# A change to a kernel

A Trainium2 kernel in raw Bass. Each change is traced through the code before it is run; then its result is given, and at the end why.

## The inputs

The reference program's inputs, by name, type and shape:

~~~text
x: float32 [128, 128, 256]
ctx_1024: float32 [128, 128, 256]
L0_attn_W_qkv: float32 [256, 768]
L0_attn_b_qkv: float32 [768]
L0_attn_W_proj: float32 [256, 256]
L0_attn_b_proj: float32 [256]
L0_xattn_Wi_w: float32 [8, 768]
L0_xattn_Wi_b: float32 [8]
L0_xattn_Wf_w: float32 [8, 768]
L0_xattn_Wf_b: float32 [8]
L0_xattn_gn_w: float32 [256]
L0_xattn_gn_b: float32 [256]
L0_ffn_W1: float32 [1024, 256]
L0_ffn_b1: float32 [1024]
L0_ffn_W2: float32 [256, 1024]
L0_ffn_b2: float32 [256]
L0_ffn_scale: float32 []
~~~

## The kernel

This version passes the check below. Parts that the changes do not touch are left out, as marked.

~~~python
from contextlib import ExitStack
import math
import numpy as np
import concourse.bass as bass
# ... lines 5 to 10 stand in the diff
P = 128
D = 256
S = 128
G = 4
N = G * S
KD = D // P
HID = 1024
KH = HID // P
HEADS = 8
HD = D // HEADS
R = 4
CB = 4
U = D // CB
EXTRA = CB * R
WD = D + EXTRA
# ... lines 26 to 32 left out
class Counter:
    def __init__(self, handle, per, base=0):
        self.h, self.per, self.base = handle, per, base
    def wait(self, eng, it, k):
        eng.wait_ge(self.h, it * self.per + (self.base + k))
class Chain(Counter):
    def start(self, it):
        self.it, self.k = it, 0
# ... lines 41 to 46 left out
def build(nc, x, ctx_in, W_qkv, b_qkv, W_proj, b_proj, Wi_w, Wi_b, Wf_w, Wf_b, gn_w, gn_b,
# ... lines 48 to 51 left out
    with ctx:
        def sb(name, shape, dt=F32):
            return ctx.enter_context(nc.sbuf_tensor(name, shape, dt))
# ... lines 55 to 57 left out
        def per_step(name, per, base=None):
            c = Counter(sem(name), per, 1 if base is None else base)
            if base is None:
                opened.append(c)
            return c
# ... lines 63 to 65 left out
        cq = sb("cq", [P, KD])
        wrow = sb("wrow", [P, D])
        c0 = sb("c0", [P, 1])
        cvp = sb("cvp", [P, D])
        gnw_b = sb("gnw_b", [P, D])
        gnb_b = sb("gnb_b", [P, D])
        b2_b = sb("b2_b", [P, D])
        sc_b = sb("sc_b", [P, 1])
# ... lines 74 to 82 stand in the diff
        sel_i = sb("sel_i", [P, 32])
        sel_f = sb("sel_f", [P, 32])
        sel_nf = sb("sel_nf", [P, 32])
# ... lines 86 to 92 stand in the diff
        dots = sb("dots", [P, G, D])
        rowterm = sb("rowterm", [P, G])
        sc = sb("sc", [P, N])
        band_a = sb("band_a", [P, N])
        band_b = sb("band_b", [P, N])
        y = sb("y", [P, N])
        nmx = sb("nmx", [P, G])
        probs = sb("probs", [P, N])
        psums = sb("psums", [P, G])
        rinv = sb("rinv", [P, G])
        PT = sb("PT", [P, N])
        pxT = sb("pxT", [P, KD, N])
        x2 = sb("x2", [P, G, D])
        xn2 = sb("xn2", [P, G, D])
        xn2T = sb("xn2T", [P, KD, N])
        qpad = sb("qpad", [P, KD, 4, N])
        ctxn = sb("ctxn", [P, G, D])
        ctxT = sb("ctxT", [P, KD, N])
        hmean = sb("hmean", [P, G * HEADS])
        vc = sb("vc", [P, G, D])
        xg = sb("xg", [P, G, D])
# ... lines 114 to 119 left out
        amr = sb("amr", [32, 2, P])
        am2 = sb("am2", [32, 2, P], BF16)
# ... lines 122 to 128 stand in the diff
        sq = sb("sq", [P, D])
        v32 = sb("v32", [P, G * HEADS])
# ... lines 131 to 135 left out
        Ng = sb("Ng", [P, G, D])
        x3 = sb("x3", [P, G, D])
# ... lines 138 to 146 stand in the diff
        hT = sb("hT", [P, KH, N])
        ot = sb("ot", [P, G, D])
# ... lines 149 to 158 left out
        TAB = [bank("TA"), bank("TB")]
        UAB = [bank("UA"), bank("UB")]
        DD = bank("DD")
        QQ = bank("QQ")
        PV = bank("PV")
        GT = bank("GT")
        UP = [QQ, DD] + UAB
        w1n = hT[:, 0:4, :].rearrange("p a b -> p (a b)").rearrange("p (k d) -> p k d", k=KH)
        w2n = hT[:, 4:8, :].rearrange("p a b -> p (a b)").rearrange("p (k h) -> p k h", k=KD)
# ... lines 168 to 170 left out
        wp = stage[:, 3072:3584].rearrange("p (k o) -> p k o", k=KD)
        bB = stage[:, 3584:4096].rearrange("p (w k n) -> p w k n", w=2, k=KD)
# ... lines 173 to 179 stand in the diff
        s_zero = sem("zeroed")
        s_idz = sem("ident_step")
        s_set_pe = sem("setup_pe")
        s_set_v = sem("setup_dve")
        s_pre_a = sem("first_log")
# ... lines 185 to 191 stand in the diff
        xn1T_mm = per_step("xn1T_mm", 2)
        ctxT_mm = per_step("ctxT_mm", 2)
        xn2T_mm = per_step("xn2T_mm", 2)
        qT_mm = per_step("qT_mm", 2)
        gate_mm = per_step("gate_mm", 1)
        xn3T_mm = per_step("xn3T_mm", 2)
        score_mm = per_step("score_mm", 1)
        gram_mm = per_step("gram_mm", 1)
        up_mm = per_step("up_mm", KH)
# ... lines 201 to 206 left out
        qk_mm = per_step("qk_mm", 2 * G)
        pv_mm = per_step("pv_mm", G)
        ht_mm = per_step("ht_mm", G)
        down_mm = per_step("down_mm", G)
        gsT_mm = per_step("gsT_mm", G)
        adapt_mm = per_step("adapt_mm", G)
        xn1T_ok = per_step("xn1T_ok", 2)
        ctxT_ok = per_step("ctxT_ok", 2)
# ... lines 215 to 223 stand in the diff
        em_ok = per_step("em_ok", 1)
        dexp_ok = per_step("dexp_ok", 2 * G)
# ... lines 226 to 231 left out
        ve_ok = [per_step("ve_ok0", 1, 1), per_step("ve_ok1", 1), per_step("ve_ok2", 1)]
        xn_ok = [per_step("xn1_ok", 1, 1), per_step("xn2_ok", 1), per_step("xn3_ok", 1)]
# ... lines 234 to 240 stand in the diff
        parts_ok = per_step("parts_ok", 1)
        md_ok = per_step("md_ok", 1)
        emT_ok = per_step("emT_ok", 1)
        gs_ok = per_step("gs_ok", G)
        c_ok = per_step("c_ok", 2 * G)
        x2_ok = per_step("x2_ok", G)
        hred_ok = per_step("hred_ok", G)
        harg_ok = per_step("harg_ok", 1)
        x3_ok = per_step("x3_ok", 1)
# ... lines 250 to 252 left out
        xg_ok = per_step("xg_ok", 1)
# ... lines 254 to 261 left out
        row = lambda a: a.rearrange("(o n) -> o n", o=1).broadcast_to([P, a.shape[0]])
        block = ctx.enter_context(nc.Block())
        @block.sync
        def _(sp):
            sp.wait_ge(s_zero, 1)
            for dst, src in (
                [(wn, W_qkv.rearrange("(k p) e -> p k e", p=P)),
                 (wp, W_proj.rearrange("(k p) o -> p k o", p=P)),
                 (bcol[:, :], b_qkv.rearrange("(n p) -> p n", p=P)),
                 (bp_b, row(b_proj)), (gnw_b[:, :], row(gn_w)), (gnb_b[:, :], row(gn_b)),
                 (b2_b[:, :], row(b2)), (sc_b[:, :], row(scale)),
                 (wg3[0:8, :], Wi_w), (wg3[8:16, :], Wf_w),
                 (w2n, W2.rearrange("(k p) h -> p k h", p=P))]
                + [(gbias[32 * b + 8 * t:32 * b + 8 * t + 8, 0:1], w.rearrange("(n o) -> n o", o=1))
                   for b in range(G) for t, w in enumerate((Wi_b, Wf_b))]
                + [(w1n[64 * (c % 2):64 * (c % 2) + 64, 2 * r + c // 2, :],
                    W1.rearrange("(r u c) d -> r c u d", r=R, c=CB)[r, c]) for r in range(R) for c in range(CB)]
                + [(b1c[64 * (c % 2):64 * (c % 2) + 64, 2 * r + c // 2:2 * r + c // 2 + 1],
                    b1.rearrange("(r u c o) -> r c u o", r=R, c=CB, o=1)[r, c]) for r in range(R) for c in range(CB)]
            ):
                sp.dma_start(dst, src, allow_slow_non_contiguous=True).then_inc(s_load, 16)
            sp.dma_start(xin[:, :, :], x_g[0]).then_inc(x_loaded.h, 16)
# ... lines 284 to 304 stand in the diff
                        sp.dma_start(Ev[r:R * CB:R, b, r * U:(r + 1) * U],
                                     xn3[9 + 2 * r:10 + 2 * r, b, :].rearrange("o (c u) -> o c u", c=CB))\
                          .then_inc(ev_loaded.h, 16)
                xn_ok[0].wait(sp, it, 0)
                xb_ok.wait(sp, it, 1)
                sp.dma_start(xin[:, :, :], x_g[nxt]).then_inc(x_loaded.h, 16)
                vc_ok.wait(sp, it, 1)
                ctxT_mm.wait(sp, it, 2)
                sp.dma_start(ctxn[:, :, :], c_g[cur]).then_inc(ctx_loaded.h, 16)
                ot_ok.wait(sp, it, G)
                sp.dma_start(o_g[f], ot[:, :, :]).then_inc(stored.h, 16)
            for it in range(2):
                step(it, min(it + 1, NG - 1), it, 0)
            with sp.Fori(2, NG - 1) as it:
# ... lines 319 to 321 left out
            x_loaded.wait(sp, STEPS, 0)
            ctx_loaded.wait(sp, STEPS, 0)
            stored.wait(sp, STEPS, 0)
        @block.gpsimd
# ... lines 326 to 332 stand in the diff
            pool.memset(ident[:, :], 0.0)
            pool.memset(sel_i[:, :], 0.0)
            pool.memset(ident_h[:, :], 0.0)
# ... lines 336 to 342 stand in the diff
                               base=0, pattern=[[-1, P]], channel_multiplier=1)
            for t, base, val in ((sel_i, 0, 1.0), (sel_f, -8, 1.0), (sel_nf, -8, -1.0)):
# ... lines 345 to 352 stand in the diff
                               base=0, pattern=[[1, P]], channel_multiplier=-1)
            pool.memset(onehot[:, 0:4, 0:1], 1.0)
            pool.memset(onehot[:, 4:8, 1:2], 1.0)
            pool.memset(ones[:, :], 1.0)
            pool.memset(lntau[:, :], LN_TAU).then_inc(s_zero, 1)
# ... lines 358 to 378 stand in the diff
                pool.tensor_tensor(vc[:, :, :].rearrange("p b (h d) -> p (b h) d", h=HEADS),
# ... lines 380 to 388 stand in the diff
                fill(it, 0)
                fill(it, 1)
                def weigh(b):
                    HT_ok.wait(pool, it, b + 1)
# ... lines 393 to 401 stand in the diff
            def ln_root(i, it):
                ve_ok[i].wait(act, it, 1)
                a.link(act, act.activation(lv[i][:, :], ve[i][:, :], ACT.Ln))
                act.activation(rs0[i][:, :], lv[i][:, :], ACT.Exp, scale=-0.5).then_inc(rs0_ok[i].h, 1)
# ... lines 406 to 409 left out
            act.activation(rs0[0][:, :], lv[0][:, :], ACT.Exp, scale=-0.5).then_inc(rs0_ok[0].h, 1)
            act.wait_ge(s_set_v, SETUP_V)
            with act.Fori(0, STEPS) as it:
                a.start(it)
                def evac(mm, ok, dst, free, bias=None):
                    for c in range(KD):
                        mm.wait(act, it, c + 1)
                        if c == 0:
                            for f in free:
                                f.wait(act, it, 0)
                        if bias is None:
                            ins = act.activation(dst[:, c, :], TAB[c][:, :], ACT.Copy)
                        else:
                            ins = act.activation(dst[:, c, :], TAB[c][:, :], ACT.Identity, bias=bias[:, c:c + 1])
                        ins.then_inc(ok.h, 1)
                evac(xn1T_mm, xn1T_ok, xn1T, [])
                evac(ctxT_mm, ctxT_ok, ctxT, [qk_mm])
# ... lines 427 to 434 stand in the diff
                act.activation(gabs[:, :], lsig[:, :], ACT.Ln, bias=1.0).then_inc(lnsig_ok.h, 1)
                act.preload_act_table(ACT.Gelu)
                score_mm.wait(act, it, 1)
                rowterm_ok.wait(act, it, 1)
                for b in range(G):
# ... lines 440 to 445 stand in the diff
                        .then_inc(h_ok.h, 1)
                act.preload_act_table_set(EXP_SET)
                def gsT_copy(b):
                    gsT_mm.wait(act, it, b + 1)
                    act.activation(gsT[0:EXTRA, :], GT[0:EXTRA, 0:S], ACT.Copy).then_inc(gsT_ok.h, 1)
# ... lines 451 to 457 stand in the diff
                    act.activation(HS[:, :], PV[:, 0:3 * P], ACT.Copy).then_inc(HS_ok.h, 1)
                def ht(b):
                    ht_mm.wait(act, it, b + 1)
                    if b == 0:
                        x3_ok.wait(act, it, 0)
                    act.activation(HT[:, b, :], PV[:, 0:3 * P], ACT.Copy).then_inc(HT_ok.h, 1)
# ... lines 464 to 468 left out
                for b in range(G):
                    ins = act.activation(probs[:, b * S:(b + 1) * S], y[:, b * S:(b + 1) * S], ACT.Exp,
                                         bias=nmx[:, b:b + 1], accum_out=psums[:, b:b + 1])
                ins.then_inc(probs_ok.h, 1)
                md_ok.wait(act, it, 1)
                act.activation(em[0:32, :], em[0:32, :], ACT.Exp, scale=-1.0, bias=lntau[0:32, :]).then_inc(em_ok.h, 1)
                PT_mm.wait(act, it, 1)
                act.activation(PT[:, :], TAB[1][:, :], ACT.Copy).then_inc(PT_ok.h, 1)
                dexp(0, 1)
                gsT_copy(0)
                for m in range(KD):
                    px_mm.wait(act, it, m + 1)
                    act.activation(pxT[:, m, :], TAB[m][:, :], ACT.Copy).then_inc(px_ok.h, 1)
# ... lines 482 to 501 left out
                act.activation(hrs0[:, :], htmp[:, :], ACT.Exp, scale=-0.5).then_inc(hrs0_ok.h, 1)
# ... lines 503 to 505 left out
        def _(dve):
            v = v_chain
            setup = [0]
            def done(ins):
                setup[0] += 1
                ins.then_inc(s_set_v, 1)
                dve.wait_ge(s_set_v, setup[0])
            def ln_stats(i, X, link, it, ok):
# ... lines 514 to 517 left out
                dve.tensor_tensor(mean[i][:, :], even[:, :, 1], odd[:, :, 1], ALU.add)
                dve.tensor_tensor(half_gap[i][:, :], even[:, :, 1], odd[:, :, 1], ALU.subtract)
                link(dve.tensor_tensor(ve[i][:, :], even[:, :, 2], odd[:, :, 2], ALU.add))
                dve.tensor_scalar(mean[i][:, :], mean[i][:, :], 0.5, None, ALU.mult)
                dve.tensor_scalar(ve[i][:, :], ve[i][:, :], 1.0 / D, EPS, ALU.mult, ALU.add)
                link(dve.scalar_tensor_tensor(half_gap[i][:, :], half_gap[i][:, :], 0.25, half_gap[i][:, :],
                                              ALU.mult, ALU.mult))
                dve.tensor_tensor(ve[i][:, :], ve[i][:, :], half_gap[i][:, :], ALU.add).then_inc(ve_ok[i].h, 1)
            def ln_apply(i, X, Xn, link):
                link(dve.tensor_tensor(nt[i][:, :], rs0[i][:, :], rs0[i][:, :], ALU.mult))
                link(dve.tensor_tensor(nt[i][:, :], nt[i][:, :], ve[i][:, :], ALU.mult))
                link(dve.tensor_scalar(nt[i][:, :], nt[i][:, :], -0.5, 1.5, ALU.mult, ALU.add))
                link(dve.tensor_tensor(rs[i][:, :], nt[i][:, :], rs0[i][:, :], ALU.mult))
                for b in range(G):
                    src, dst = X[:, b, :], Xn[:, b, :]
                    if i == 2:
                        src = src.rearrange("p (u c) -> p c u", c=CB)
                        dst = dst.rearrange("p (c u) -> p c u", c=CB)
                    ins = dve.tensor_scalar(dst, src, mean[i][:, b:b + 1], rs[i][:, b:b + 1], ALU.subtract, ALU.mult)
                ins.then_inc(xn_ok[i].h, 1)
            dve.wait_ge(x_loaded.h, 16)
            ln_stats(0, xin, done, 0, None)
            dve.wait_ge(rs0_ok[0].h, 1)
# ... lines 541 to 548 stand in the diff
            for i in range(4):
                done(dve.tensor_copy(
                    w1p[i].rearrange("p (q c u) -> p q c u", q=4, c=2),
                    w1n[:, 4 * (i % 2):4 * (i % 2) + 4, :].rearrange("p q (u c) -> p q c u", c=CB)
                    [:, :, 2 * (i // 2):2 * (i // 2) + 2, :]))
                done(dve.tensor_copy(
# ... lines 555 to 557 left out
            for w in range(3):
                n += 1
                dve.wait_ge(s_set_pe, n)
                done(dve.tensor_copy(wT[:, w, :, :].rearrange("p k d -> p (k d)"), TAB[w % 2][:, :]))
            for k in range(KD):
                n += 1
                dve.wait_ge(s_set_pe, n)
                done(dve.tensor_copy(A_w[:, k, :], UAB[k][:, 0:D]))
            for k in range(KD):
                n += 1
                dve.wait_ge(s_set_pe, n)
                done(dve.tensor_copy(Wvp[:, k, :], UAB[k][:, 0:D]))
            n += 1
            dve.wait_ge(s_set_pe, n)
            done(dve.tensor_scalar(wrow[:, :], DD[:, 0:D], SCALE, None, ALU.mult))
            done(dve.tensor_tensor(cvp[:, :], DD[:, D:2 * D], bp_b, ALU.add))
            done(dve.tensor_copy(cq[:, :], QQ[:, 0:KD]))
            done(dve.tensor_scalar(c0[:, :], QQ[:, KD:KD + 1], SCALE, None, ALU.mult))
            n += 1
            dve.wait_ge(s_set_pe, n)
            done(dve.tensor_copy(WgT[:, :, 0:16], PV[:, 0:64].rearrange("p (k n) -> p k n", k=4)))
# ... lines 579 to 591 stand in the diff
                v.start(it)
                link = lambda ins: v.link(dve, ins)
                x3_ok.wait(dve, it, 0)
                ln_stats(2, x3, link, it, None)
                ctx_loaded.wait(dve, it, 0)
                vc_ok.wait(dve, it, 0)
                link(dve.tensor_reduce(hmean[:, :], ctxn[:, :, :].rearrange("p b (h d) -> p (b h) d", h=HEADS),
                                       AX_X, ALU.add))
                dve.tensor_scalar(hmean[:, :], hmean[:, :], 1.0 / HD, None, ALU.mult).then_inc(hmean_ok.h, 1)
                rs0_ok[2].wait(dve, it, 1)
                e_loaded.wait(dve, it, 0)
                ev_loaded.wait(dve, it, 0)
                ln_apply(2, x3, xn3, link)
                for b in range(G):
                    ins = dve.tensor_tensor_reduce(dots[:, b, :], xn1[:, b, :], wrow[:, :], 1.0, 0.0, ALU.mult, ALU.add,
                                                   rowterm[:, b:b + 1])
                link(ins)
                sc_ok.wait(dve, it, 0)
# ... lines 610 to 618 stand in the diff
                   .then_inc(csum_ok.h, 1)
                sc_ok.wait(dve, it, 1)
                link(dve.tensor_scalar(band_a[:, :], sc[:, :], BANDS[0], 0.3, ALU.is_ge, ALU.mult))
                dve.tensor_scalar(band_b[:, :], sc[:, :], BANDS[3], None, ALU.is_gt)
                link(dve.scalar_tensor_tensor(band_a[:, :], sc[:, :], BANDS[1], band_a[:, :], ALU.is_ge, ALU.max))
                link(dve.scalar_tensor_tensor(band_b[:, :], sc[:, :], BANDS[2], band_b[:, :], ALU.is_gt, ALU.add))
                link(dve.scalar_tensor_tensor(band_a[:, :], band_b[:, :], 0.5, band_a[:, :], ALU.mult, ALU.add))
                link(dve.scalar_tensor_tensor(y[:, :], band_a[:, :], 0.1, sc[:, :], ALU.max, ALU.mult))
                link(dve.tensor_reduce(nmx[:, :], y[:, :].rearrange("p (b t) -> p b t", b=G), AX_X, ALU.max))
                dve.tensor_scalar(nmx[:, :], nmx[:, :], -1.0, None, ALU.mult).then_inc(y_ok.h, 1)
                sel_mm.wait(dve, it, 1)
                dve.tensor_copy(acs[:, :], GT[0:32, 0:2 * P]).then_inc(acs_ok.h, 1)
# ... lines 631 to 634 left out
                link(dve.tensor_tensor(em[0:32, :], am[:, 1, :], acs[:, P:2 * P], ALU.add))
                dve.tensor_scalar(em[0:32, :], em[0:32, :], -25.0, None, ALU.max).then_inc(md_ok.h, 1)
                link(dve.tensor_scalar(am[:, 1, :], am[:, 1, :], -1.0, None, ALU.mult))
                d_mm.wait(dve, it, 0)
                link(dve.tensor_copy(parts[0:32, :, :], am[:, :, :]))
                link(dve.tensor_tensor(amr[:, :, :], am[:, :, :], parts[0:32, :, :], ALU.subtract))
                link(dve.tensor_copy(am2[:, :, :], amr[:, :, :]))
                dve.tensor_copy(parts[32:64, :, :], am2[:, :, :])
                dve.tensor_tensor(parts[64:96, :, :], amr[:, :, :], am2[:, :, :], ALU.subtract)\
                   .then_inc(parts_ok.h, 1)
                def g_out(b):
                    down_mm.wait(dve, it, b + 1)
                    gsT_mm.wait(dve, it, b)
                    dve.tensor_scalar(gs[:, :], UAB[b % 2][:, D:WD], sc_b[:, 0:1], None, ALU.mult)\
                        .then_inc(gs_ok.h, 1)
                def o_out(b):
# ... lines 651 to 654 left out
                    dve.tensor_tensor(ot[:, b, :], UAB[b % 2][:, 0:D], xf[:, b, :], ALU.add).then_inc(ot_ok.h, 1)
                def weigh_qk(b, hf):
                    k = 2 * b + hf
                    dexp_ok.wait(dve, it, k + 1)
# ... lines 659 to 665 stand in the diff
                    cd = cden[:, 8 * b:8 * b + 8].rearrange("p (e g) -> p e g", e=2)
                    sums = HT[:, b, D:D + P].rearrange("p (g e) -> p e g", g=4)[:, 0:2, :]
                    link(dve.scalar_tensor_tensor(cd, sums, -1.0,
                                                  emT[:, 8 * b:8 * b + 8].rearrange("p (e g) -> p e g", e=2),
                                                  ALU.mult, ALU.max))
                    dve.tensor_tensor(cd, cd, sums, ALU.max)
                    sq_ok.wait(dve, it, b + 1)
                    dve.tensor_reduce(v32[:, 8 * b:8 * b + 8], sq[:, :].rearrange("p (h d) -> p h d", h=HEADS),
                                      AX_X, ALU.add).then_inc(hred_ok.h, 1)
                weigh_qk(0, 0)
                probs_ok.wait(dve, it, 1)
                link(dve.reciprocal(rinv[:, :], psums[:, :]))
# ... lines 678 to 680 left out
                dve.tensor_copy(emT[:, :], GT[:, 0:32]).then_inc(emT_ok.h, 1)
                emT_ok.wait(dve, it, 1)
                x_loaded.wait(dve, it, 16)
                ln_stats(0, xin, link, it, None)
# ... lines 685 to 688 left out
                ln_apply(0, xin, xn1, link)
                weigh_qk(1, 0)
                g_out(1)
                xb_ok.wait(dve, it, 1)
                xg_ok.wait(dve, it, 1)
# ... lines 694 to 700 stand in the diff
                x2_ok.wait(dve, it, G)
                ln_stats(1, x2, link, it, None)
                weigh_qk(2, 0)
                rs0_ok[1].wait(dve, it, 1)
                ln_apply(1, x2, xn2, link)
# ... lines 706 to 714 left out
                link(dve.tensor_scalar(cden[:, :], cden[:, :], TAU * 1e-6, CLAMP, ALU.add, ALU.min))
                link(dve.scalar_tensor_tensor(cden[:, :], cden[:, :], EPS, cden[:, :], ALU.mult, ALU.mult))
                dve.scalar_tensor_tensor(harg[:, :], v32[:, :], 1.0 / HD, cden[:, :], ALU.mult, ALU.add)\
# ... lines 718 to 721 left out
                link(dve.tensor_tensor(hrs[:, :], hrs0[:, :], hrs0[:, :], ALU.mult))
                link(dve.tensor_tensor(hrs[:, :], hrs[:, :], harg[:, :], ALU.mult))
                link(dve.tensor_scalar(hrs[:, :], hrs[:, :], -0.5, 1.5, ALU.mult, ALU.add))
                link(dve.tensor_tensor(hrs[:, :], hrs[:, :], hrs0[:, :], ALU.mult))
                ng_ok.wait(dve, it, G)
                xf_ok.wait(dve, it, 1)
                link(dve.tensor_tensor(x3[:, :, :].rearrange("p b (h d) -> p (b h) d", h=HEADS),
                                       Ng[:, :, :].rearrange("p b (h d) -> p (b h) d", h=HEADS),
                                       hrs[:, :].unsqueeze(2).broadcast_to([P, G * HEADS, HD]), ALU.mult))
                dve.tensor_tensor(x3[:, :, :], x3[:, :, :], xg[:, :, :], ALU.add).then_inc(x3_ok.h, 1)
# ... lines 732 to 734 left out
        def _(pe):
            def transposes(src, it, mm, waits):
                for c in range(KD):
                    for w, k in waits:
                        w.wait(pe, it, k)
                    for b in range(G):
                        ins = pe.transpose(TAB[c][:, b * S:(b + 1) * S], src[:, b, c * P:(c + 1) * P], ident[:, :])
# ... lines 742 to 744 left out
            for w in range(3):
                if w == 2:
                    pe.wait_ge(s_set_v, V_WT)
                for ec in range(KD):
                    for kd in range(KD):
                        ins = pe.transpose(TAB[w % 2][:, ec * D + kd * P:ec * D + kd * P + P],
                                           wn[:, kd, w * D + ec * P:w * D + ec * P + P], ident[:, :])
                ins.then_inc(s_set_pe, 1)
            pe.wait_ge(s_set_v, V_WT + 2)
            for k in range(KD):
                for ec in range(KD):
                    ins = pe.matmul(UAB[k][:, 0:D], wT[:, 0, ec, k * P:(k + 1) * P], wT[:, 1, ec, :],
                                    start=(ec == 0), stop=(ec == 1))
                ins.then_inc(s_set_pe, 1)
            for k in range(KD):
                pe.wait_ge(s_set_v, V_WT + 3 + k)
                for ec in range(KD):
                    ins = pe.matmul(UAB[k][:, 0:D], wT[:, 2, ec, k * P:(k + 1) * P], wp[:, ec, :],
                                    start=(ec == 0), stop=(ec == 1))
                ins.then_inc(s_set_pe, 1)
            for ec in range(KD):
                pe.matmul(DD[:, 0:D], bB[:, 0, ec, :], wT[:, 0, ec, :], start=(ec == 0), stop=(ec == 1))
            for ec in range(KD):
                pe.matmul(DD[:, D:2 * D], bB[:, 1, ec, :], wp[:, ec, :], start=(ec == 0), stop=(ec == 1))
            for m in range(KD):
                for ec in range(KD):
                    pe.matmul(QQ[:, m:m + 1], wT[:, 1, ec, m * P:(m + 1) * P], bcol[:, ec:ec + 1],
                              start=(ec == 0), stop=(ec == 1))
            for ec in range(KD):
                ins = pe.matmul(QQ[:, KD:KD + 1], bB[:, 0, ec, :], bcol[:, ec:ec + 1], start=(ec == 0), stop=(ec == 1))
            ins.then_inc(s_set_pe, 1)
            for k in range(4):
                src = wg3[0:16, k * P:(k + 1) * P] if k < 2 else wgn[0:16, (k - 2) * P:(k - 1) * P]
# ... lines 778 to 790 stand in the diff
                        ins = pe.transpose(TAB[i % 2][:, kk * D + oc * P:kk * D + oc * P + P], src, ident[:, :])
                ins.then_inc(s_set_pe, 1)
            pe.wait_ge(s_set_v, SETUP_V)
            with pe.Fori(0, STEPS) as it:
                transposes(xn1, it, xn1T_mm, [(xn_ok[0], 0), (x2_ok, 0)])
                ctx_loaded.wait(pe, it, 0)
                transposes(ctxn, it, ctxT_mm, [(xn1T_ok, 2)])
                xn_ok[1].wait(pe, it, 0)
                transposes(xn2, it, xn2T_mm, [(ctxT_ok, 2)])
                for m in range(KD):
                    xn2T_ok.wait(pe, it, m + 1)
                    for k in range(KD):
                        ins = pe.matmul(TAB[m][:, :], A_w[:, k, m * P:(m + 1) * P], xn1T[:, k, :],
                                        start=(k == 0), stop=(k == 1))
                    ins.then_inc(qT_mm.h, 1)
                gsT_ok.wait(pe, it, 0)
                for k in range(4):
                    src = xn2T if k < 2 else ctxT
                    for b in range(G):
                        ins = pe.matmul(GT[32 * b:32 * b + 32, 0:S], WgT[:, k, :], src[:, k % 2, b * S:(b + 1) * S],
                                        start=(k == 0), stop=(k == 3))
# ... lines 812 to 823 stand in the diff
                        ins = pe.matmul(TAB[0][:, b * S:(b + 1) * S], qT[:, k, b * S:(b + 1) * S],
                                        xn1T[:, k, b * S:(b + 1) * S], start=(k == 0), stop=(k == 1))
                ins.then_inc(score_mm.h, 1)
                def up(hc):
                    if hc == 0:
                        c_ok.wait(pe, it, 0)
                    elif hc == 1:
                        dexp_ok.wait(pe, it, 0)
                    elif hc == 2:
# ... lines 833 to 850 stand in the diff
                pe.matmul(GT[0:32, P:2 * P], sel_f[:, :], csum[:, :], start=True, stop=True).then_inc(sel_mm.h, 1)
                up(2)
# ... lines 853 to 855 left out
                for hc in range(4, KH):
                    up(hc)
                    up_adapter(hc - 2)
                up_adapter(KH - 2)
                up_adapter(KH - 1)
                def down(b):
                    fill_ok.wait(pe, it, b + 1)
                    if b < 2:
                        h_ok.wait(pe, it, KH)
# ... lines 865 to 871 stand in the diff
                    w.wait(pe, it, k)
                    gs_ok.wait(pe, it, b + 1)
                    pe.transpose(GT[0:EXTRA, 0:S], gs[:, :], ident[:, :]).then_inc(gsT_mm.h, 1)
                def adapt(b):
                    gsT_ok.wait(pe, it, b + 1)
                    if b == 0:
                        ev_loaded.wait(pe, it, R * G * 16)
                    pe.matmul(UAB[b % 2][:, 0:D], gsT[:, :], Ev[:, b, :], start=False, stop=True,
                              skip_group_check=True).then_inc(adapt_mm.h, 1)
                def decay(b, hf):
                    k = 2 * b + hf
                    dexp_ok.wait(pe, it, k)
# ... lines 884 to 894 stand in the diff
                    c_ok.wait(pe, it, 2 * b + hf)
                    if b == 0 and hf == 0:
                        qpad_loaded.wait(pe, it, 8 * 16)
                    pe.matmul(QQ[:, :], ctxT[:, hf, b * S:(b + 1) * S], qpad[:, hf, :, b * S:(b + 1) * S],
                              start=True, stop=True).then_inc(qk_mm.h, 1)
                def pv(b):
                    HT_ok.wait(pe, it, b)
                    c_ok.wait(pe, it, 2 * b + 2)
# ... lines 903 to 923 left out
                for b in range(G):
                    ins = pe.transpose(TAB[1][:, b * S:(b + 1) * S], probs[:, b * S:(b + 1) * S], ident[:, :])
# ... lines 926 to 931 left out
                for m in range(KD):
                    for b in range(G):
                        ins = pe.matmul(TAB[m][:, b * S:(b + 1) * S], xn1[:, b, m * P:(m + 1) * P],
                                        PT[:, b * S:(b + 1) * S], start=True, stop=True)
# ... lines 936 to 938 left out
                pe.transpose(GT[:, 0:P], em[:, :], ident[:, :]).then_inc(em_mm.h, 1)
# ... lines 940 to 945 left out
                for b in range(G):
                    for k in range(KD):
                        ins = pe.matmul(TAB[b // 2][:, (b % 2) * D:(b % 2) * D + D], pxT[:, k, b * S:(b + 1) * S],
# ... lines 949 to 972 left out
                adapt(2)
                down(3)
# ... lines 975 to 981 stand in the diff
    import concourse.bacc as bacc
    from concourse.bass_utils import run_bass_kernel_spmd
# ... lines 984 to 993 left out
        args.append(nc.dram_tensor(name, a.shape, mybir.dt.from_np(a.dtype), kind="ExternalInput").ap())
# ... lines 995 to 998 left out
~~~

## The check

Each version is built for the chip and then run in the instruction-level simulator with its race detector on. The run must end, and the outputs must be finite and agree with the reference within bounds. A version can fail by a data race, a semaphore race, a deadlock, NaN or inf, wrong values, a read of memory that it has not written, or a refusal by the build. The simulator fills memory that was never written with NaN and refuses most reads of bytes that still belong to an earlier tile.

## Change 1, to the kernel above

~~~diff
--- before.py
+++ after.py
@@ -5,6 +5,7 @@
 from concourse import mybir
 F32 = mybir.dt.float32
 BF16 = mybir.dt.bfloat16
+F32R = mybir.dt.float32r
 ACT = mybir.ActivationFunctionType
 ALU = mybir.AluOpType
 AX_X = mybir.AxisListType.X
@@ -74,9 +75,10 @@
         b1c = sb("b1c", [P, KH])
         WgT = sb("WgT", [P, 4, 32])
         gbias = sb("gbias", [P, 1])
-        W1T = sb("W1T", [P, KD, HID])
-        W2x = [sb(f"W2x{i}", [P, KH, WD]) for i in range(2)]
-        pick = sb("pick", [96, 32, P], BF16)
+        W1h = sb("W1h", [P, KD, HID], F32R)
+        W1l = sb("W1l", [P, KD, HID], F32R)
+        W2x = sb("W2x", [P, KH, WD])
+        pick = sb("pick", [96, 32], BF16)
         ident_h = sb("ident_h", [P, P], BF16)
         later = sb("later", [P, P], BF16)
         onehot = sb("onehot", [P, HEADS, 32])
@@ -86,7 +88,6 @@
         ones = sb("ones", [P, P])
         lntau = sb("lntau", [P, 1])
         xin = sb("xin", [P, G, D])
-        xb = sb("xb", [P, G, D])
         xn1 = sb("xn1", [P, G, D])
         xn1T = sb("xn1T", [P, KD, N])
         qT = sb("qT", [P, KD, N])
@@ -122,7 +123,7 @@
         parts = sb("parts", [96, 2, P], BF16)
         em = sb("em", [P, P])
         emT = sb("emT", [P, 32])
-        dx = [sb(f"dx{i}", [P, 4, P]) for i in range(2)]
+        dx = [qT[:, i, :] for i in range(2)]
         C = sb("C", [P, HEADS, P])
         HS = sb("HS", [P, 3 * P])
         HT = sb("HT", [P, G, 3 * P])
@@ -138,9 +139,12 @@
         xf = sb("xf", [P, G, D])
         xn3 = sb("xn3", [P, G, D])
         xn3T = sb("xn3T", [P, KD, N])
-        tg = sb("tg", [P, S])
-        Tt = sb("Tt", [P, N])
-        Et = sb("Et", [P, HID])
+        xn3h = sb("xn3h", [P, KD, N], F32R)
+        xn3l = sb("xn3l", [P, KD, N], F32R)
+        Z = sb("Z", [P, KD, G, 32])
+        Eraw = sb("Eraw", [G * R, HID])
+        Et = sb("Et", [P, HID], F32R)
+        Tt = sb("Tt", [P, N], F32R)
         Ev = sb("Ev", [P, G, D])
         gs = sb("gs", [P, EXTRA])
         gsT = sb("gsT", [P, S])
@@ -173,7 +177,7 @@
         bcol = sb("bcol", [P, 6])
         wgn = xn1T[:, 0, :].rearrange("p n -> p n")
         wg3 = xn2T[:, :, :].rearrange("p a b -> p (a b)")[0:16, 0:3 * D]
-        bp_b = dots[:, 0, :]
+        bp_b = sc[:, 0:D]
         w1p = [t[:, 2 * j:2 * j + 2, :].rearrange("p a b -> p (a b)") for t in (Ng, ot) for j in range(2)]
         w2p = [C[:, 4 * j:4 * j + 4, :].rearrange("p a b -> p (a b)") for j in range(2)] + [pxT[:, j, :] for j in range(2)]
         s_load = sem("weights_loaded")
@@ -185,7 +189,6 @@
         x_loaded = per_step("x_loaded", 16, 16)
         ctx_loaded = per_step("ctx_loaded", 16, 16)
         qpad_loaded = per_step("qpad_loaded", 8 * 16)
-        t_loaded = per_step("t_loaded", G * 16)
         e_loaded = per_step("e_loaded", R * 16)
         ev_loaded = per_step("ev_loaded", R * G * 16)
         stored = per_step("stored", 16)
@@ -215,9 +218,11 @@
         xn2T_ok = per_step("xn2T_ok", 2)
         qT_ok = per_step("qT_ok", 2)
         xn3T_ok = per_step("xn3T_ok", 2)
+        xn3h_ok = per_step("xn3h_ok", 2)
         sc_ok = per_step("sc_ok", 1)
         h_ok = per_step("h_ok", KH)
         lnsig_ok = per_step("lnsig_ok", 1)
+        adapter_ok = per_step("adapter_ok", 1)
         probs_ok = per_step("probs_ok", 1)
         PT_ok = per_step("PT_ok", 1)
         px_ok = per_step("px_ok", 2)
@@ -234,7 +239,10 @@
         rowterm_ok = per_step("rowterm_ok", 1)
         hmean_ok = per_step("hmean_ok", 1)
         gate_ok = per_step("gate_ok", 1)
-        tg_ok = per_step("tg_ok", 1)
+        z_ok = per_step("z_ok", 1)
+        xn3l_ok = per_step("xn3l_ok", 2)
+        e_ok = per_step("e_ok", 2)
+        t_ok = per_step("t_ok", 2)
         y_ok = per_step("y_ok", 1)
         csum_ok = per_step("csum_ok", 1)
         acs_ok = per_step("acs_ok", 1)
@@ -284,21 +292,20 @@
             sp.dma_start(ctxn[:, :, :], c_g[0]).then_inc(ctx_loaded.h, 16)
             sp.wait_ge(s_set_v, SETUP_V)
             def step(it, nxt, cur, f):
-                qk_mm.wait(sp, it, 0)
-                for c in range(KD):
-                    xn2T_ok.wait(sp, it, c + 1)
+                def q_rows(c):
                     for r in range(4):
                         sp.dma_start(qpad[32 * r:32 * r + 32, c, r, :], xn2T[32 * r:32 * r + 32, c, :])\
                           .then_inc(qpad_loaded.h, 16)
+                qk_mm.wait(sp, it, 0)
+                xn2T_ok.wait(sp, it, 1)
+                q_rows(0)
                 xn_ok[2].wait(sp, it, 1)
-                up_mm.wait(sp, it, 0)
+                adapter_ok.wait(sp, it, 0)
                 for r in range(R):
-                    sp.dma_start(Et[r:4 * G:R, r * D:(r + 1) * D],
-                                 xn3[1 + 2 * r:2 + 2 * r, :, :]).then_inc(e_loaded.h, 16)
-                tg_ok.wait(sp, it, 1)
-                for b in range(G):
-                    sp.dma_start(Tt[R * b:R * b + R, b * S:(b + 1) * S], tg[32 * b:32 * b + R, :])\
-                      .then_inc(t_loaded.h, 16)
+                    sp.dma_start(Eraw[r::R, r * D:(r + 1) * D], xn3[1 + 2 * r:2 + 2 * r, :, :])\
+                      .then_inc(e_loaded.h, 16)
+                xn2T_ok.wait(sp, it, 2)
+                q_rows(1)
                 adapt_mm.wait(sp, it, 0)
                 for r in range(R):
                     for b in range(G):
@@ -326,7 +333,7 @@
         def _(pool):
             for c in opened:
                 pool.sem_inc(c.h, 1)
-            for t in (x2, xn2, x3, xn3, ctxT, Tt, Et, Ev, gsT, em, W2x[0], W2x[1], WgT, gbias):
+            for t in (x2, xn2, x3, xn3, ctxT, Z, Tt, Eraw, Et, Ev, gsT, em, W2x, WgT, gbias):
                 flat = t[tuple([slice(None)] * len(t.shape))]
                 last = pool.memset(flat, 0.0)
             last.then_inc(s_idz, 1)
@@ -336,7 +343,7 @@
             pool.memset(later[:, :], 0.0)
             pool.memset(sel_f[:, :], 0.0)
             pool.memset(sel_nf[:, :], 0.0)
-            pool.memset(pick[:, :, :], 0.0)
+            pool.memset(pick[:, :], 0.0)
             pool.memset(onehot[:, :, :], 0.0).then_inc(s_idz, 1)
             pool.wait_ge(s_idz, 2)
             pool.affine_select(out=ident[:, :], in_=ident[:, :], compare_op=ALU.not_equal, fill=1.0,
@@ -345,8 +352,8 @@
                 v = t[:, :].rearrange("p (b h) -> p b h", b=G)
                 pool.affine_select(out=v, in_=v, compare_op=ALU.not_equal, fill=val, base=base,
                                    pattern=[[-32, G], [-1, 8]], channel_multiplier=1)
-            pool.affine_select(out=pick[0:32, :, :], in_=pick[0:32, :, :], compare_op=ALU.not_equal, fill=1.0,
-                               base=0, pattern=[[-1, 32], [0, P]], channel_multiplier=1)
+            pool.affine_select(out=pick[0:32, :], in_=pick[0:32, :], compare_op=ALU.not_equal, fill=1.0,
+                               base=0, pattern=[[-1, 32]], channel_multiplier=1)
             pool.affine_select(out=ident_h[:, :], in_=ident_h[:, :], compare_op=ALU.not_equal, fill=1.0,
                                base=0, pattern=[[-1, P]], channel_multiplier=1)
             pool.affine_select(out=later[:, :], in_=later[:, :], compare_op=ALU.is_ge, fill=-1e30,
@@ -358,21 +365,23 @@
             pool.wait_ge(s_load, 16 * LOADS)
             pool.wait_ge(s_set_v, SETUP_V)
             def fill(it, b):
-                if b >= 2:
-                    down_mm.wait(pool, it, b - 1)
-                else:
+                if b == 0:
                     xn3T_ok.wait(pool, it, 2)
-                    down_mm.wait(pool, it, 0)
-                w = W2x[b % 2]
+                down_mm.wait(pool, it, b)
                 for c in range(CB):
                     tokens = xn3T[:, :, b * S + 10:b * S + 10 + 2 * R:2]
-                    ins = pool.tensor_tensor(w[:, 2 * c:2 * c + 2, D + R * c:D + R * c + R], tokens,
+                    ins = pool.tensor_tensor(W2x[:, 2 * c:2 * c + 2, D + R * c:D + R * c + R], tokens,
                                              ones[:, 0:2 * R].rearrange("p (k r) -> p k r", k=2), ALU.mult)
                 ins.then_inc(fill_ok.h, 1)
             with pool.Fori(0, STEPS) as it:
+                x2_ok.wait(pool, it, 0)
+                x3_ok.wait(pool, it, 0)
+                pool.tensor_tensor(xg[:, :, :], x2[:, :, :], gnb_b[:, :].unsqueeze(1).broadcast_to([P, G, D]),
+                                   ALU.add).then_inc(xg_ok.h, 1)
                 x_loaded.wait(pool, it, 0)
-                x2_ok.wait(pool, it, 0)
-                pool.tensor_tensor(xb[:, :, :], xin[:, :, :], cvp[:, :].unsqueeze(1).broadcast_to([P, G, D]),
+                xn_ok[1].wait(pool, it, 0)
+                xg_ok.wait(pool, it, 1)
+                pool.tensor_tensor(x2[:, :, :], xin[:, :, :], cvp[:, :].unsqueeze(1).broadcast_to([P, G, D]),
                                    ALU.add).then_inc(xb_ok.h, 1)
                 hmean_ok.wait(pool, it, 1)
                 pv_mm.wait(pool, it, 0)
@@ -380,9 +389,6 @@
                                    ctxn[:, :, :].rearrange("p b (h d) -> p (b h) d", h=HEADS),
                                    hmean[:, :].unsqueeze(2).broadcast_to([P, G * HEADS, HD]),
                                    ALU.subtract).then_inc(vc_ok.h, 1)
-                x3_ok.wait(pool, it, 0)
-                pool.tensor_tensor(xg[:, :, :], x2[:, :, :], gnb_b[:, :].unsqueeze(1).broadcast_to([P, G, D]),
-                                   ALU.add).then_inc(xg_ok.h, 1)
                 ot_ok.wait(pool, it, 0)
                 pool.tensor_tensor(xf[:, :, :], x3[:, :, :], b2_b[:, :].unsqueeze(1).broadcast_to([P, G, D]),
                                    ALU.add).then_inc(xf_ok.h, 1)
@@ -393,9 +399,10 @@
                     pool.tensor_tensor(Ng[:, b, :], HT[:, b, 0:D], gnw_b[:, :], ALU.mult).then_inc(ng_ok.h, 1)
                 fill(it, 2)
                 weigh(0)
+                weigh(1)
+                weigh(2)
                 fill(it, 3)
-                for b in range(1, G):
-                    weigh(b)
+                weigh(3)
         @block.scalar
         def _(act):
             a = a_chain
@@ -427,8 +434,13 @@
                 qpad_loaded.wait(act, it, 0)
                 evac(xn2T_mm, xn2T_ok, xn2T, [])
                 ln_root(2, it)
-                evac(qT_mm, qT_ok, qT, [], bias=cq)
-                evac(xn3T_mm, xn3T_ok, xn3T, [down_mm])
+                evac(qT_mm, qT_ok, qT, [c_ok], bias=cq)
+                for c in range(KD):
+                    xn3T_mm.wait(act, it, c + 1)
+                    if c == 0:
+                        down_mm.wait(act, it, 0)
+                    act.activation(xn3T[:, c, :], TAB[c][:, :], ACT.Copy).then_inc(xn3T_ok.h, 1)
+                    act.activation(xn3h[:, c, :], TAB[c][:, :], ACT.Copy).then_inc(xn3h_ok.h, 1)
                 gate_ok.wait(act, it, 1)
                 a.link(act, act.activation(gabs[:, :], gate[:, :], ACT.Abs))
                 a.link(act, act.activation(lsig[:, :], gabs[:, :], ACT.Exp, scale=-1.0))
@@ -440,6 +452,14 @@
                     ins = act.activation(sc[:, b * S:(b + 1) * S], TAB[0][:, b * S:(b + 1) * S], ACT.Identity,
                                          bias=rowterm[:, b:b + 1], scale=SCALE)
                 ins.then_inc(sc_ok.h, 1)
+                e_ok.wait(act, it, 1)
+                act.activation(Et[64:80, :], Et[0:16, :].bitcast(F32), ACT.Copy)
+                e_ok.wait(act, it, 2)
+                act.activation(Et[96:112, :], Et[32:48, :].bitcast(F32), ACT.Copy)
+                t_ok.wait(act, it, 1)
+                act.activation(Tt[32:48, :], Tt[0:16, :].bitcast(F32), ACT.Copy)
+                t_ok.wait(act, it, 2)
+                act.activation(Tt[96:112, :], Tt[64:80, :].bitcast(F32), ACT.Copy).then_inc(adapter_ok.h, 1)
                 for hc in range(KH):
                     up_mm.wait(act, it, hc + 1)
                     act.activation(hT[:, hc, :], UP[hc % 4][:, :], ACT.Gelu, bias=b1c[:, hc:hc + 1])\
@@ -451,7 +471,7 @@
                 def dexp(b, hf):
                     d_mm.wait(act, it, 2 * b + hf + 1)
                     c_ok.wait(act, it, 2 * b + hf - 1) if 2 * b + hf >= 1 else c_ok.wait(act, it, 0)
-                    act.activation(dx[hf][:, :, :].rearrange("p h i -> p (h i)"), DD[:, :], ACT.Exp)\
+                    act.activation(dx[hf], DD[:, :], ACT.Exp)\
                         .then_inc(dexp_ok.h, 1)
                 def hs(b):
                     pv_mm.wait(act, it, b + 1)
@@ -541,8 +561,8 @@
             ln_apply(0, xin, xn1, done)
             dve.wait_ge(s_zero, 1)
             dve.wait_ge(s_load, 16 * LOADS)
-            done(dve.tensor_copy(pick[32:64, :, :], pick[0:32, :, :]))
-            done(dve.tensor_copy(pick[64:96, :, :], pick[0:32, :, :]))
+            done(dve.tensor_copy(pick[32:64, :], pick[0:32, :]))
+            done(dve.tensor_copy(pick[64:96, :], pick[0:32, :]))
             done(dve.tensor_copy(bB, bcol[:, 2:6].rearrange("p (w k) -> p w k", w=2).unsqueeze(3)
                                  .broadcast_to([P, 2, KD, P])))
             done(dve.tensor_tensor(wgn[0:16, 0:D], wg3[:, D:2 * D], wg3[:, 2 * D:3 * D], ALU.add))
@@ -579,13 +599,15 @@
             for i in range(4):
                 n += 1
                 dve.wait_ge(s_set_pe, n)
-                done(dve.tensor_copy(W1T[:, i // 2, (i % 2) * 512:(i % 2) * 512 + 512], TAB[i % 2][:, :]))
+                hi = W1h[:, i // 2, (i % 2) * 512:(i % 2) * 512 + 512]
+                done(dve.tensor_copy(hi, TAB[i % 2][:, :]))
+                done(dve.tensor_tensor(W1l[:, i // 2, (i % 2) * 512:(i % 2) * 512 + 512], TAB[i % 2][:, :],
+                                       hi.bitcast(F32), ALU.subtract))
             for i in range(4):
                 n += 1
                 dve.wait_ge(s_set_pe, n)
                 src = TAB[i % 2][:, :].rearrange("p (k o) -> p k o", k=2)
-                dve.tensor_copy(W2x[0][:, 2 * i:2 * i + 2, 0:D], src)
-                done(dve.tensor_copy(W2x[1][:, 2 * i:2 * i + 2, 0:D], src))
+                done(dve.tensor_copy(W2x[:, 2 * i:2 * i + 2, 0:D], src))
             done(dve.memset(stage, 0.0))
             assert setup[0] == SETUP_V, setup[0]
             with dve.Fori(0, STEPS) as it:
@@ -610,9 +632,26 @@
                 dve.tensor_scalar(rowterm[:, :], rowterm[:, :], c0[:, 0:1], None, ALU.add).then_inc(rowterm_ok.h, 1)
                 gate_mm.wait(dve, it, 1)
                 dve.tensor_scalar(gate[:, :], GT[:, 0:P], gbias[:, 0:1], None, ALU.add).then_inc(gate_ok.h, 1)
+                xn3T_ok.wait(dve, it, 2)
+                for b in range(G):
+                    ins = dve.tensor_copy(Z[:, :, b, R * b:R * b + R],
+                                          xn3T[:, :, b * S + 2:b * S + 2 + 2 * R:2])
+                ins.then_inc(z_ok.h, 1)
+                for c in range(KD):
+                    xn3h_ok.wait(dve, it, c + 1)
+                    dve.tensor_tensor(xn3l[:, c, :], xn3T[:, c, :], xn3h[:, c, :].bitcast(F32), ALU.subtract)\
+                       .then_inc(xn3l_ok.h, 1)
+                e_loaded.wait(dve, it, R * 16)
+                up_mm.wait(dve, it, 0)
+                dve.tensor_copy(Et[0:16, :], Eraw[:, :]).then_inc(e_ok.h, 1)
+                e_ok.wait(dve, it, 1)
+                dve.tensor_tensor(Et[32:48, :], Eraw[:, :], Et[0:16, :].bitcast(F32), ALU.subtract)\
+                   .then_inc(e_ok.h, 1)
                 gram_mm.wait(dve, it, 1)
-                t_loaded.wait(dve, it, 0)
-                dve.tensor_scalar(tg[:, :], GT[:, 0:P], sc_b[:, 0:1], None, ALU.mult).then_inc(tg_ok.h, 1)
+                dve.tensor_scalar(Tt[0:16, :], GT[0:16, :], sc_b[0:16, 0:1], None, ALU.mult).then_inc(t_ok.h, 1)
+                t_ok.wait(dve, it, 1)
+                dve.scalar_tensor_tensor(Tt[64:80, :], GT[0:16, :], sc_b[0:16, 0:1], Tt[0:16, :].bitcast(F32),
+                                         ALU.mult, ALU.subtract).then_inc(t_ok.h, 1)
                 lnsig_ok.wait(dve, it, 1)
                 link(dve.scalar_tensor_tensor(lsig[:, :], gate[:, :], 0.0, gabs[:, :], ALU.min, ALU.subtract))
                 dve.tensor_tensor_scan(csum[:, :], ones[:, :], lsig[:, :], 0.0, ALU.mult, ALU.add)\
@@ -659,7 +698,7 @@
                     qk_mm.wait(dve, it, k + 1)
                     pv_mm.wait(dve, it, b)
                     dve.tensor_tensor(C[:, 4 * hf:4 * hf + 4, :].rearrange("p h i -> p (h i)"),
-                                      dx[hf][:, :, :].rearrange("p h i -> p (h i)"), QQ[:, :], ALU.mult)\
+                                      dx[hf], QQ[:, :], ALU.mult)\
                         .then_inc(c_ok.h, 1)
                 def head_sums(b):
                     HT_ok.wait(dve, it, b + 1)
@@ -694,7 +733,7 @@
                 for b in range(G):
                     wv_mm.wait(dve, it, b // 2 + 1)
                     ins = dve.scalar_tensor_tensor(x2[:, b, :], TAB[b // 2][:, (b % 2) * D:(b % 2) * D + D],
-                                                   rinv[:, b:b + 1], xb[:, b, :], ALU.mult, ALU.add)
+                                                   rinv[:, b:b + 1], x2[:, b, :], ALU.mult, ALU.add)
                     ins.then_inc(x2_ok.h, 1)
                 head_sums(0)
                 weigh_qk(1, 1)
@@ -778,13 +817,13 @@
                 ins = pe.transpose(PV[:, 16 * k:16 * k + 16], src, ident[0:16, 0:16])
             ins.then_inc(s_set_pe, 1)
             for i in range(4):
-                pe.wait_ge(s_set_v, V_TAB + i)
+                pe.wait_ge(s_set_v, V_TAB + 2 * i)
                 for q in range(4):
                     src = w1p[i][:, q * P:(q + 1) * P]
                     ins = pe.transpose(TAB[i % 2][:, q * P:(q + 1) * P], src, ident[:, :])
                 ins.then_inc(s_set_pe, 1)
             for i in range(4):
-                pe.wait_ge(s_set_v, V_TAB + 4 + i)
+                pe.wait_ge(s_set_v, V_TAB + 8 + i)
                 for kk in range(2):
                     for oc in range(KD):
                         src = w2p[i][:, oc * D + kk * P:oc * D + kk * P + P]
@@ -812,12 +851,13 @@
                 ins.then_inc(gate_mm.h, 1)
                 xn_ok[2].wait(pe, it, 1)
                 transposes(xn3, it, xn3T_mm, [(qT_ok, 2)])
-                xn3T_ok.wait(pe, it, 2)
+                xn3h_ok.wait(pe, it, 2)
                 gate_ok.wait(pe, it, 1)
-                for k in range(KD):
-                    for b in range(G):
-                        ins = pe.matmul(GT[32 * b:32 * b + 32, 0:S], xn3T[:, k, b * S + 2:b * S + 66:2],
-                                        xn3T[:, k, b * S:(b + 1) * S], start=(k == 0), stop=(k == 1))
+                z_ok.wait(pe, it, 1)
+                for b in range(G):
+                    for k in range(KD):
+                        ins = pe.matmul(GT[0:32, b * S:(b + 1) * S], Z[:, k, b, :], xn3T[:, k, b * S:(b + 1) * S],
+                                        start=(k == 0), stop=(k == 1))
                 ins.then_inc(gram_mm.h, 1)
                 for b in range(G):
                     for k in range(KD):
@@ -833,18 +873,20 @@
                         ot_ok.wait(pe, it, 0)
                     elif hc >= 4:
                         h_ok.wait(pe, it, hc - 3)
-                    for k in range(KD):
-                        pe.matmul(UP[hc % 4][:, :], W1T[:, k, hc * P:(hc + 1) * P], xn3T[:, k, :],
-                                  start=(k == 0), stop=False)
+                    for w, xt in ((W1h, xn3h), (W1l, xn3h), (W1h, xn3l)):
+                        for k in range(KD):
+                            if hc == 0 and xt is xn3l:
+                                xn3l_ok.wait(pe, it, k + 1)
+                            pe.matmul(UP[hc % 4][:, :], w[:, k, hc * P:(hc + 1) * P], xt[:, k, :],
+                                      start=(w is W1h and xt is xn3h and k == 0), stop=False)
                 def up_adapter(hc):
                     if hc == 0:
-                        e_loaded.wait(pe, it, R * 16)
-                        t_loaded.wait(pe, it, G * 16)
+                        adapter_ok.wait(pe, it, 1)
                     pe.matmul(UP[hc % 4][:, :], Et[:, hc * P:(hc + 1) * P], Tt[:, :], start=False, stop=True)\
                       .then_inc(up_mm.h, 1)
                 up(0)
                 up(1)
-                tg_ok.wait(pe, it, 1)
+                t_ok.wait(pe, it, 2)
                 csum_ok.wait(pe, it, 1)
                 pe.matmul(GT[0:32, 0:P], sel_i[:, :], gate[:, :], start=True, stop=False)
                 pe.matmul(GT[0:32, 0:P], sel_nf[:, :], csum[:, :], start=False, stop=True)
@@ -865,7 +907,7 @@
                     else:
                         ot_ok.wait(pe, it, b - 1)
                     for k in range(KH):
-                        ins = pe.matmul(UAB[b % 2][:, 0:WD], hT[:, k, b * S:(b + 1) * S], W2x[b % 2][:, k, :],
+                        ins = pe.matmul(UAB[b % 2][:, 0:WD], hT[:, k, b * S:(b + 1) * S], W2x[:, k, :],
                                         start=(k == 0), stop=(k == KH - 1))
                     ins.then_inc(down_mm.h, 1)
                 def turn_g(b, w, k):
@@ -884,11 +926,12 @@
                     if k == 0:
                         parts_ok.wait(pe, it, 1)
                     h0 = HEADS * b + 4 * hf
-                    pe.matmul(DD[:, :], parts[:, 0, :], pick[:, h0:h0 + 4, :], start=True, stop=True)
+                    pe.matmul(DD[:, :], parts[:, 0, :], pick[:, h0:h0 + 4].unsqueeze(2).broadcast_to([96, 4, P]),
+                              start=True, stop=True)
                     pe.matmul(DD[:, :], ident_h[:, :], later[:, :].unsqueeze(1).broadcast_to([P, 4, P]),
                               start=False, stop=True, skip_group_check=True)
                     for h in range(4):
-                        ins = pe.matmul(DD[:, h * P:(h + 1) * P], pick[:, h0 + h, :], parts[:, 1, :],
+                        ins = pe.matmul(DD[:, h * P:(h + 1) * P], pick[:, h0 + h:h0 + h + 1].broadcast_to([96, P]), parts[:, 1, :],
                                         start=False, stop=True, skip_group_check=True)
                     ins.then_inc(d_mm.h, 1)
                 def qk(b, hf):
@@ -975,7 +1018,7 @@
                 turn_g(3, gsT_ok, 3)
                 adapt(3)
 LOADS = 11 + 8 + 16 + 16
-SETUP_V = 7 + 4 + 8 + 3 + 2 + 2 + 4 + 1 + 4 + 4 + 1
+SETUP_V = 7 + 4 + 8 + 3 + 2 + 2 + 4 + 1 + 8 + 4 + 1
 V_WT = 7 + 4 + 8 + 1
 V_TAB = 7 + 4 + 8 + 3 + 2 + 2 + 4 + 1
 def kernel(**inputs):
~~~

### Trace

1. The hunks in order.
   - F32R name added.
   - W1T becomes W1h/W1l (F32R); two W2x become one; pick shrinks to [96,32].
   - xb goes (its sum now lives in x2); dx aliases qT.
   - tg goes; xn3h, xn3l, Z and Eraw are new; Et and Tt become F32R.
   - bp_b moves from dots to sc.
   - t_loaded and tg_ok go; xn3h_ok, adapter_ok, z_ok, xn3l_ok, e_ok and t_ok come.
   - SP reorders the qpad DMAs and loads Eraw; Pool changes its memsets, pick, `fill`, the xg/xb order and `weigh`.
   - ACT evacuates xn3h and duplicates rows of Et and Tt; DVE builds the splits, Z, Et and Tt.
   - PE rewrites gram (bank GT), up, adapter, down and decay; setup counts change.

2. Space. Removed bytes per partition: W1T 8192, one W2x 8704, pick 8128, xb 4096, dx 4096, tg 512, total 33728. Added: W1h and W1l 16384, xn3h and xn3l 8192, Z 1024, Eraw 4096, total 29696. The total falls by 4032. Semaphores rise by four.

3. Setup counts. Each W1 trip now has two `done` calls: 8 in the sum, then 4 for W2x, and the constant reads `... + 8 + 4 + 1`. V_TAB is 31. PE's i=2 waits for 35, and the copy and subtraction of i=0 from TAB[0] end at 33. The first W2 transposes wait for 39, the end of all eight. `done` waits after the hi copy, so W1l reads finished bytes. bp_b in `sc[:, 0:D]` is read for cvp before ACT passes `act.wait_ge(s_set_v, SETUP_V)` and writes sc.

4. Can x2 hold both the sum and the result? On trip `it` Pool waits `x2_ok` (it,0) and `x3_ok` (it,0), reads the old x2 into xg, then waits `xn_ok[1]` (it,0) and `xg_ok` (it,1) before overwriting it. At it=0 the opening increments satisfy the base of 1 and x2 is zeroed. At it=5 `xn_ok[1]` needs 6: one opening plus five applies, so the last reader is done. DVE waits `xb_ok` and `xg_ok` (it,1) before the in-place update. The removed lower `x3_ok` wait also guarded xf, but it now stands at the loop top, earlier on the same queue. SP still reloads xin only after `xb_ok` (it,1). Closed.

5. Does dx collide with qT? Score reads qT on PE before any decay; dexp waits `d_mm`, whose matmuls follow it, and the Trainium skill's tensor page says matmuls start and complete in program order. The next qT evacuation has `[c_ok]` as its free list: it*8+1, i.e. all eight DVE reads of the previous trip. Inside a trip, dexp k=2 waits `c_ok` 1, the read of dx[0] at k=0. Shapes agree at [128,512].

6. SP order. Can the Eraw load block? `xn_ok[2]` (it,1) comes from `ln_apply(2)`, which needs only previous-trip DMA counts. `adapter_ok` (it,0) follows ACT's wait for `e_ok` 2, hence both DVE reads of Eraw. q_rows(1) follows `xn2T_ok` 2, and only the full 128 of `qpad_loaded` is waited for. The `Eraw[r::R]` rows r, r+4, r+8, r+12 take a [1,4,256] source; sizes match.

7. Gram. Z places tokens 2,4,6,8 of block b in columns 4b..4b+3; the rest stays zero from the memset. So GT rows 0:16, columns b*128.., carry nonzero rows only for block b, and `Tt[0:16]` is block-diagonal. For b=1 `start` clears the bank's bits, but group b=0 has already stopped; with b outside k no two groups are open at once. GT is free after `gate_ok`, and sel waits `t_ok` 2, past both DVE reads. z_ok precedes the matmuls.

8. Split buffers across trips. xn3h is written after ACT's `down_mm` (it,0), so all previous ups are past; DVE's xn3l write follows `xn3h_ok` and inherits that. xn3T readers: Z by z_ok, xn3l by xn3l_ok at hc=0, fill by fill_ok, all ahead of down on PE. Score overwrites TAB[0] only after `xn3h_ok` 2, the second ACT read of both banks. The up group starts once: only W1h with xn3h and k=0.

9. Adapter rows. Et holds hi, lo, hi, lo at 0, 32, 64, 96; Tt holds hi, hi, lo, lo. All four products arise, and other rows are zero. DVE writes after `up_mm` (it,0): the last adapters have finished. ACT copies after e_ok 1, 2 and t_ok 1, 2; adapter_ok rides on the last copy, and ScalarE is strict FIFO. Both SBUF inputs of the Et subtraction start at partition 0, and the Tt subtraction has one PSUM tensor input, within the skill's VectorE limit. F32R outputs are written by the engines under that dtype, both operands of each such matmul are F32R, and arithmetic reads use `bitcast(F32)`.

10. Is there a wait cycle here? ACT raises lnsig_ok, then sc_ok, before `e_ok.wait`. DVE reaches e and t without waiting for either. PE issues gram before up, and up(0) needs xn3l, which precedes e. Closed.

11. One W2x: fill(b) waits `down_mm` (it,b), down(b) waits fill_ok b+1. Trip: fill 0, down 0, fill 1, down 1, with no overlap of read and write. Pool now runs weigh(1) and weigh(2) before fill(3). Can HT_ok 3 depend on down(3)? After down(3) PE has only turn_g(3) and adapt(3), so pv(3) lies earlier, and `HT_ok.wait(pe, it, b)` makes it need HT_ok 3. ACT therefore must finish ht(2) ahead of gsT_copy(3), or the passing version would already have stopped. No cycle.

12. pick broadcasts. The moving form is [96,4,128] with step 0, as the later mask has; the stationary form is [96,128] with step 0 on the free dimension, with dim 0 still the partitions. Values equal the old replicated table. Its selects read after s_idz 2, and DVE copies rows 32:96 after s_zero.

13. Weighing. No suspicion stayed open. The riskiest change is the in-place x2, closed by `xn_ok[1].wait(pool, it, 0)` and `xg_ok.wait(pool, it, 1)`; next is the single W2x, closed by `down_mm.wait(pool, it, b)`. What remains is a builder objection to F32R operands, such as the Pool memset of Et and Tt, on which the Trainium skill does not say. The forecast is a pass.

Verdict before the run: it passes the check (chance of passing: 80 in 100).

### Result

The version was refused by the build.

~~~text
AssertionError: memset: ap has dtype dt.float32r, which MEMSET cannot write (the compiler back end fails NEFF generation with NCC_IXCG864, an ISA check); memset a float32 bitcast of the access pattern instead, ap.bitcast(dt.float32), which fills it with the constant's float32 bits (a float32r matmul truncates the low 12 mantissa bits of whatever the tile holds)
  line 1039, in kernel: build(nc, *args, out)
  line 332, in build: @block.gpsimd
  line 338, in _: last = pool.memset(flat, 0.0)
~~~

## Trying a fix

Step 13 named this objection to the Pool memset of `Et` and `Tt`. Line 338, `last = pool.memset(flat, 0.0)`, meets `Tt` first, with dtype float32r, and is refused; `Et` would follow. Both views need `bitcast(F32)`, which keeps their matmul dtype.

~~~diff
--- before.py
+++ after.py
@@ -336,5 +336,5 @@
             for t in (x2, xn2, x3, xn3, ctxT, Z, Tt, Eraw, Et, Ev, gsT, em, W2x, WgT, gbias):
                 flat = t[tuple([slice(None)] * len(t.shape))]
-                last = pool.memset(flat, 0.0)
+                last = pool.memset(flat.bitcast(F32) if t is Tt or t is Et else flat, 0.0)
             last.then_inc(s_idz, 1)
             pool.memset(ident[:, :], 0.0)
~~~

Only `Tt` and `Et` in the memset list are F32R, so both fills become legal and still write zero bits; no count, space or order changes. The other printed memsets name tiles that are not F32R. The refusal stopped the build early, so a second objection to F32R, at the bitcast reads or the split matmuls, or wrong values could still show. The traced orders favour a pass. Chance of passing: 77 in 100.

The patched version passed the check.

The run confirms that the refusal was the only fault the check found: with both tiles filled through a float32 view, the version builds and passes, though it was not run on a chip. The patch cures the fault for the check. It gives up nothing of the change: the zero bits, the order and the float32r matmuls stay. No other printed memset needs mending.

## Why change 1 failed

The deciding rule comes from the message: MEMSET cannot write a float32r access pattern, and the same bytes can be filled through a float32 bitcast instead. The loop and its memset also stand in the passing kernel, where `sb` gave `Et` and `Tt` its default, `dt=F32`, and so kept the fill legal. Zero has the same bits under either dtype, so the rows that no later instruction writes still get their zeros.

On a chip. The build refuses this version, so no program exists and nothing reaches a chip.

The trace in hindsight. Step 13 met the right line, "a builder objection to F32R operands, such as the Pool memset of Et and Tt", and then forecast a pass. Its opening, "No suspicion stayed open", was false, since this one was never closed.

Step 9 had accepted "F32R outputs are written by the engines under that dtype", which covers the ACT and DVE writes, without treating the memset as an instruction with an output dtype of its own. The printed code shows the retyped tiles in a loop whose body memsets each under its declared dtype, while the change's own arithmetic reads go through `bitcast(F32)`. That contrast was a reason to question the memset; the refusal itself is stated only by the message.

Step 2's space total and its count of semaphores hold. The patched version's pass shows no second fault behind the refusal.

To carry over. When a change retypes a tile to float32r, list every instruction that writes it, unchanged initialising memsets included; this builder refuses a MEMSET on a float32r access pattern and takes a float32 bitcast of it.
